# A change to a kernel

A Trainium2 kernel in raw Bass. Each change is traced through the code before it is run; then its result is given, and at the end why.

## The inputs

From the reference program:

~~~python
kernel_name = 'mk_prb_d1_jaxref_r8_7a434a'
_drawn_inputs = setup_inputs
def setup_inputs(seed: int=0):
    np.random.seed(seed)
    _w = jnp.asarray
    def _L0_attn_setup():
        import jax, jax.numpy as jnp
        import numpy as np
        B, N, D = (8, 128, 512)
        H = 8
        HEAD_DIM = D // H
        E = HEAD_DIM // H
        key = jax.random.key(seed)
        ks = jax.random.split(key, 7)
        s = 0.02
        return {'x': jax.random.normal(ks[0], (B, N, D), dtype=jnp.float32), 'Wqk_w': jax.random.normal(ks[1], (2 * HEAD_DIM, D), dtype=jnp.float32) * s, 'Wqk_b': jnp.zeros((2 * HEAD_DIM,), dtype=jnp.float32), 'Wv_w': jax.random.normal(ks[2], (HEAD_DIM, D), dtype=jnp.float32) * s, 'Wv_b': jnp.zeros((HEAD_DIM,), dtype=jnp.float32), 'Wo_w': jax.random.normal(ks[3], (D, HEAD_DIM), dtype=jnp.float32) * s, 'Wo_b': jnp.zeros((D,), dtype=jnp.float32)}
    _L0_attn_in = _L0_attn_setup()
    def _L0_ffn_setup():
        import jax, jax.numpy as jnp
        import numpy as np
        TOP_K = 2
        key = jax.random.key(seed)
        k0, k1, k2 = jax.random.split(key, 3)
        B, S, D, H, E = (4, 256, 512, 512, 8)
        sc = 1.0 / np.sqrt(D).astype(np.float32)
        x = jax.random.normal(k0, (B, S, D), dtype=jnp.float32)
        W_gate = jax.random.normal(k1, (D, E), dtype=jnp.float32) * sc
        b_gate = jnp.zeros((E,), dtype=jnp.float32)
        W_e = jax.random.normal(k2, (E, D, H), dtype=jnp.float32) * sc
        b_e = jnp.zeros((E, H), dtype=jnp.float32)
        return {'x': x, 'W_gate': W_gate, 'b_gate': b_gate, 'W_e': W_e, 'b_e': b_e}
    _L0_ffn_in = _L0_ffn_setup()
    _d = {'L0_attn_x': _L0_attn_in['x'], 'L0_attn_Wqk_w': _L0_attn_in['Wqk_w'], 'L0_attn_Wqk_b': _L0_attn_in['Wqk_b'], 'L0_attn_Wv_w': _L0_attn_in['Wv_w'], 'L0_attn_Wv_b': _L0_attn_in['Wv_b'], 'L0_attn_Wo_w': _L0_attn_in['Wo_w'], 'L0_attn_Wo_b': _L0_attn_in['Wo_b'], 'L0_ffn_W_gate': _L0_ffn_in['W_gate'], 'L0_ffn_b_gate': _L0_ffn_in['b_gate'], 'L0_ffn_W_e': _L0_ffn_in['W_e'], 'L0_ffn_b_e': _L0_ffn_in['b_e']}
    _x0 = _d['L0_attn_x']
    _d['L0_attn_x'] = jax.random.normal(jax.random.fold_in(jax.random.key(seed), 1), (4, 512, 512), dtype=_x0.dtype)
    del _x0
    return _d
def setup_inputs(seed=0):
    import zlib
    import numpy as np
    out = dict(_drawn_inputs(seed))
    spreads = {'L0_attn_Wqk_b': (0.0, 0.8),
     'L0_attn_Wv_b': (0.0, 0.8),
     'L0_attn_Wo_b': (0.0, 0.1),
     'L0_ffn_b_gate': (0.0, 0.1),
     'L0_ffn_b_e': (0.0, 0.1)}
    factors = {'L0_attn_Wqk_w': 8.0, 'L0_attn_Wv_w': 8.0, 'L0_attn_Wo_w': 8.0}
    for name, (base, spread) in spreads.items():
        noise = np.random.default_rng([zlib.crc32(name.encode()), seed]).standard_normal(out[name].shape)
        drawn = base * np.exp(spread * noise) if base else spread * noise
        out[name] = jnp.asarray(drawn.astype(out[name].dtype))
    for name, factor in factors.items():
        out[name] = (out[name] * factor).astype(out[name].dtype)
    return out
~~~

## The kernel

This version passes the check below. Parts that the changes do not touch are left out, as marked.

~~~python
from contextlib import ExitStack
import concourse.bass as bass
from concourse import mybir
F32 = mybir.dt.float32
F32R = mybir.dt.float32r
BF16 = mybir.dt.bfloat16
F16 = mybir.dt.float16
I32 = mybir.dt.int32
U32 = mybir.dt.uint32
ALU = mybir.AluOpType
ACT = mybir.ActivationFunctionType
AX = mybir.AxisListType
P = 128
B, N, D = 4, 512, 512
T = B * N
NT = T // P
KC = D // P
H, HE = 8, 8
HD = H * HE
G = 2
HG = H // G
NE, F = 8, 512
QT = N // P
NS = (2 * T + NE * (P - 1)) // P
NSE = NS + NS % 2
NC = 2 * NT
EPS = 1e-5
BY_128 = 1.5 * 2.0 ** 30
VC = HE + 1
V0 = 2 * HD
GC = V0 + H * VC
PW = GC + NE
RI = 6
RW = 5
RING = 3
GROUPS = ((0, 2), (2, 4), (4, 6), (6, 8), (8, 12), (12, 16))
RX = 14
XF = 12
LATE = 4
NW = 2 * LATE
SCALES_AT = {0: 4, 2: 5}
SPLIT_STEP = dict(zip((5, 7, 9, 11, 13, 15), range(NW - 2)))
W_STEP = {0: 0, 1: 1, 3: 2, 5: 3, 7: 4, 9: 5, 11: 6, 12: 7}
LATE_STEP = {13: (LATE,), 14: (LATE + 1,), 15: (LATE + 2, LATE + 3)}
TOPS_AT = {8: (0,), **{i: (2 * i - 17, 2 * i - 16) for i in range(9, NT)}}
AFTER = NE - 1
K_LAY, Q_LAY = (0, 1, 1, 1), (0, 2, 0, 2)
FREE_0, FREE_1 = NT, 2 * NT
SCORES_AT = 5, 21
FIRST_UNIT_AT = NS - 2
assert SCORES_AT[0] + H * QT // 2 <= SCORES_AT[1] and SCORES_AT[1] + H * QT // 2 <= FIRST_UNIT_AT
FIRST_HALF, HALVES = 2, 48
BY_ROWS = [(b, g) for b in range(B - 1) for g in range(G)]
def attention_and_experts(nc, x, wqk, bqk, wv, bv, wo, bo, wg, bg, we, be, out):
    x_rows = x.rearrange("b n d -> (b n) d")
    out_rows = out.rearrange("b n d -> (b n) d")
    xn_dram = nc.dram_tensor("xn_rows", (T, D), F32).ap()
    y_dram = nc.dram_tensor("expert_rows", (NS * P, F), F32).ap()
    ctx = ExitStack()
    with ctx:
        def sb(name, shape, dt, where=ctx):
            return where.enter_context(nc.sbuf_tensor(name, shape, dt))
        def sem(name):
            return ctx.enter_context(nc.semaphore(name))
        ident = sb("ident", [P, P], F32)
        ones = sb("ones", [P, P], BF16)
        const_era = ExitStack()
        before = sb("before", [P, P], BF16, const_era)
# ... lines 69 to 94 left out
        row_in = sb("row_in", [P, RI, D], F32, rows_era)
# ... lines 96 to 111 left out
        t_hi = sb("t_hi", [P, 2, D], F32R, turned_era)
        t_lo = sb("t_lo", [P, 2, D], F32R, turned_era)
# ... lines 114 to 153 left out
        ps_l = ctx.enter_context(nc.psum_tensor("ps_l", [P, 4, 512], F32))
        ps_r = ctx.enter_context(nc.psum_tensor("ps_r", [P, RING, 512], F32))
        ps_o = ctx.enter_context(nc.psum_tensor("ps_o", [P, 512], F32))
        ps_y, ps_t = ps_l[:, 0:2, :], ps_l[:, 2:4, :]
# ... lines 158 to 185 left out
        w_in = [sem(f"w_in{s}") for s in range(RW)]
        late_in = [sem(f"late_in{s}") for s in range(NE - LATE)]
        w_hi_made = sem("w_hi_made")
        w_lo_made = sem("w_lo_made")
        bias_e_in = [sem(f"bias_e_in{k}") for k in range(2)]
        mask_ready = sem("mask_ready")
        ramp_ready = sem("ramp_ready")
        counted = sem("counted")
        experts_known = sem("experts_known")
        hot_ready = sem("hot_ready")
        pairs_ready = sem("pairs_ready")
        values_hot = sem("values_hot")
        tokens_found = sem("tokens_found")
        gather_ready = sem("gather_ready")
        rows_in = [sem(f"rows_in{s}") for s in range(RI)]
        rows_turned = sem("rows_turned")
        rows_hi = sem("rows_hi")
        rows_lo = sem("rows_lo")
        y_made = sem("y_made")
        y_biased = sem("y_biased")
        y_done = sem("y_done")
        y_out = [sem(f"y_out{s}") for s in range(4)]
        k_laid = [sem(f"k_laid{b}") for b in range(B)]
        q_laid = [sem(f"q_laid{b}") for b in range(B)]
        misc_filled = sem("misc_filled")
        freed_by_act = sem("freed_by_act")
        freed_by_dve = sem("freed_by_dve")
        scores_ready = sem("scores_ready")
        max_laid = sem("max_laid")
        max_moved = sem("max_moved")
        logits_ready = sem("logits_ready")
        exp_done = sem("exp_done")
        pv_done = sem("pv_done")
        values_wide = sem("values_wide")
        o_kept = sem("o_kept")
        o_laid = sem("o_laid")
        acc_in = [sem(f"acc_in{i}") for i in range(NT)]
# ... lines 223 to 228 left out
        def first_values(b):
            return v_first[:, b - 1] if b else v_first_0[:]
        def second_values(b):
            return v_second[:, QT * (b - 1):QT * b] if b else v_second_0[:]
        def unit_jobs(b, u):
            plan = {(0, 2): [("max", 1, 1)], (0, 3): [("k", 3, 0)], (0, 4): [("k", 3, 1)], (0, 5): [("q", 3, 0)], (0, 7): [("q", 3, 1)],
                    (1, 0): [("max", 2, 0)], (2, 0): [("max", 2, 1)], (2, 5): [("max", 3, 0)], (3, 2): [("max", 3, 1)]}.get((b, u), [])
            if b == B - 1:
                return plan + {2: [("o", b - 1, 0)], 3: [("turn", b - 1, 0)], 4: [("out", b - 1, 0), ("out", b - 1, 1)],
                               5: [("out", b - 1, 2)], 6: [("out", b - 1, 3), ("o", b, 0)]}.get(u, [])
            last = {2: [("o", b - 1, 0)], 3: [("turn", b - 1, 0)], 4: [("out", b - 1, 0)], 5: [("out", b - 1, 1)],
                    6: [("out", b - 1, 2)], 7: [("out", b - 1, 3)]}.get(u, [])
            return plan + (last if b >= 1 else [])
        def tile_jobs(n):
            return {14: [("max", 0, 0)], 18: [("k", 1, 0), ("k", 1, 1)],
                    20: [("q", 1, 0), ("q", 1, 1)], 22: [("max", 0, 1)], 30: [("max", 1, 0)], 32: [("k", 2, 0), ("k", 2, 1)],
                    34: [("q", 2, 0), ("q", 2, 1)], FIRST_UNIT_AT: [("first", 0, j) for j in range(HG)]}.get(n, [])
        def batch_scores(b, first, count):
            return [("score", b, HG * (a // (HG * QT)) + a % HG, a // HG % QT) for a in range(first, first + count)]
        def tile_scores(n):
            for b in range(2):
                k = n - SCORES_AT[b]
                if 0 <= k < H * QT // 2 and k % 2 == 0:
                    return batch_scores(b, 2 * k, HG)
            return []
        def tile_maxima(n):
            for b in range(2):
                k = n - SCORES_AT[b]
                if 0 <= k < H * QT // 2:
                    return batch_scores(b, 2 * k, 2)
            return []
        def spread_scores():
            halves = [[] for t in range(2 * 2 * HG * B)]
            left = [("score", b, g * HG + j, i) for b in range(2, B) for g in range(G) for i in range(QT) for j in range(HG)]
            for k in range(HALVES):
                t = FIRST_HALF + k
                for n in range(2 * H * QT * k // HALVES, 2 * H * QT * (k + 1) // HALVES):
                    taken = [item[2] % HG for item in halves[t]] + [2 * (t % 2), 2 * (t % 2) + 1]
                    item = [item for item in left if item[2] % HG not in taken][0]
                    left.remove(item)
                    halves[t].append(item)
            return halves
        half_scores = spread_scores()
        TAIL = ("o", 0), ("o", 1), ("turn", 0), ("out", 0), ("turn", 1), ("out", 1), ("out", 2), ("out", 3)
        LAST = 2 * HG * B - 1
        query_halves = [slice(N // 2 * part, N // 2 * (part + 1)) for part in range(2)]
        ring = [("k", 0, 0), ("k", 0, 1), ("q", 0, 0), ("q", 0, 1)]
        for n in range(NS):
            ring += tile_scores(n) + tile_jobs(n)
        for b in range(B):
            for u in range(2 * HG):
                t = 2 * (2 * HG * b + u)
                ring += half_scores[t] + unit_jobs(b, u) + half_scores[t + 1]
        in_tiles = 4 + sum(len(tile_scores(n) + tile_jobs(n)) for n in range(NS))
        last_jobs = [job for u in range(HG, 2 * HG) for job in unit_jobs(B - 1, u)]
        in_bank = {item: n % (RING + 1) if n < in_tiles else (n - in_tiles) % RING for n, item in enumerate(ring)}
        in_bank |= {job: n % (RING - 1) for n, job in enumerate(last_jobs)}
        user_before = {item: [other for other in ring[:n] if in_bank[other] == in_bank[item]][-1:] for n, item in enumerate(ring)}
        KEPT = ("k", "q", "max", "turn", "first")
        score_no = {item: n for n, item in enumerate(item for item in ring if item[0] == "score")}
        misc_no = {item: n for n, item in enumerate(item for item in ring if item[0] != "score")}
        act_no = {item: n for n, item in enumerate(item for item in ring if item[0] in KEPT)}
        dve_no = {item: n for n, item in enumerate(item for item in ring if item[0] not in KEPT)}
        group_scores = {(b, g): [item for item in ring if item[0] == "score" and item[1] == b and item[2] // HG == g] for b in range(B) for g in range(G)}
        def ring_bank(item):
            return ps_r[:, in_bank[item], :] if in_bank[item] < RING else ps_o[:]
        def wait_kept(eng, item):
            if item[0] in KEPT:
                eng.wait_ge(freed_by_act, act_no[item] + 1)
            else:
                eng.wait_ge(freed_by_dve, dve_no[item] + 1)
        def wait_bank(eng, item):
            for other in user_before[item]:
                wait_kept(eng, other)
        def wait_moved(eng, b, g):
            eng.wait_ge(max_moved, 16 * 2 * QT * (G * b + g + 1))
        def wait_filled(eng, job):
            eng.wait_ge(misc_filled, misc_no[job] + 1)
        def wait_tail(eng, kind, part):
            eng.wait_ge(misc_filled, len(misc_no) + TAIL.index((kind, part)) + 1)
        def logit_pair(half):
            return (ps_t, ps_y)[half]
        def last_sums(part):
            return (ps_o[:], ps_r[:, RING - 1, :])[part]
        def tail_bank(i):
            return (ps_l[:, 2, :], ps_r[:, 2, :], ps_o[:], ps_l[:, 3, :])[i]
        def v_columns(ap):
            return ap[:, :, V0:GC].rearrange("p c (h e) -> p c h e", e=VC)
        ramp_ps, lower_ps = ps_t[:, 0, 0:NSE], ps_t[:, 0, NE * NE:2 * NE * NE].rearrange("p (e f) -> p e f", e=NE)
        pairs_ps, tokens_ps = ps_t[:, 0, P:2 * P], ps_t[:, 0, 3 * P + 2 * NC:3 * P + 3 * NC]
        ramp_pairs = pairs_ps.bitcast(F16).rearrange("p (c k) -> p c k", k=2)
        token_pairs = tokens_ps[:, 0:NC // 2].bitcast(F16).rearrange("p (j k) -> p j k", k=2)
        place = ps_t[:, 0, 2 * P:2 * P + NT * NE].rearrange("p (i e) -> p i e", e=NE)
        slot_f = ps_t[:, 0, 3 * P:3 * P + NC].rearrange("p (r i) -> p r i", r=2)
        assert NSE <= NE * NE and 2 * NE * NE <= P and NT * NE <= P and T <= 2 ** 11 and (NT - 2) % 2 == 0
        slot_t = ps_t[:, 0, 3 * P + NC:3 * P + 2 * NC].rearrange("p (r i) -> p r i", r=2)
        wp_ps = ps_r[:, 0:2, :].rearrange("p a (c n) -> p (a c) n", c=2)[:, :, 0:3 * HD]
        def x_buf(i):
            at = i % RX
            if at < RI:
                return row_in[:, at, :]
            return w_split[:, NE - 1, (at - RI) // KC, (at - RI) % KC, :].bitcast(F32)
        def x_landed(eng, i):
            eng.wait_ge(x_in[i % RX], 16 * (i // RX + 1))
        gate_ps = ps_y[:, 0, 0:KC * NE]
        gate_t = gate_ps.rearrange("p (e c) -> p c e", c=KC)
        wo_ps = ps_t[:, 1, :].rearrange("k (c p) -> k c p", c=KC)
        bias_ps = ps_y[:, 1, 0:PW]
        gate_raw = w_split[0:KC, NE - 2, 1, 0:2, :].bitcast(F32).rearrange("c a n -> c (a n)")
        bias_row = w_split[0:1, NE - 2, 1, 2, 0:PW].bitcast(F32)
        one_row = w_split[0:1, NE - 2, 1, 3, 0:P].bitcast(F32)
        def by_columns(w):
            return w[:].rearrange("k (p c) -> k c p", c=KC)
        def weight_buf(n):
            return w_split[:, NE - 2, 0, n, :].bitcast(F32)
        def norm_group(i):
            return [first <= i < end for first, end in GROUPS].index(True)
        def lay_out(eng, step, steps, b, which):
            s, first, hi_at, lo_at, laid = ((0, 0.0, (2, 10), 18, q_laid[b]) if which == "q" else
                                            (1, 1.0, (2, 18), 10, k_laid[b]))
            exact = proj[:, QT * b:QT * (b + 1), 0:2 * HD].rearrange("p i (h e s) -> p i h e s", e=HE, s=2)[:, :, :, :, s]
            heads = lay[(Q_LAY if which == "q" else K_LAY)[b]][:].rearrange("p i (h c) -> p i h c", c=32)
            for at in hi_at:
                eng.tensor_copy(heads[:, :, :, at:at + HE].bitcast(F32R), exact).then_inc(step, 1)
            eng.memset(heads[:, :, :, 0:2], first).then_inc(step, 1)
            steps[0] += 3
            eng.wait_ge(step, steps[0])
            eng.tensor_tensor(heads[:, :, :, lo_at:lo_at + HE], exact, heads[:, :, :, hi_at[0]:hi_at[0] + HE],
                              ALU.subtract).then_inc(laid, 1)
        block = ctx.enter_context(nc.Block())
        @block.sync
        def _(sp):
            def load_x(i):
                if i >= RX:
                    sp.wait_ge(xn_made, i - RX + 1)
                sp.dma_start(x_buf(i), x_rows[i * P:(i + 1) * P, :]).then_inc(x_in[i % RX], 16)
            def load_w(c):
                if c >= RW:
                    sp.wait_ge(w_hi_made, c - RW + 1)
                e, half = divmod(c, 2)
                src = we[e].rearrange("(c p) h -> p c h", p=P)[:, 2 * half:2 * half + 2, :]
                sp.dma_start(w_split[:, e, 1, 2 * half:2 * half + 2, :].bitcast(F32), src).then_inc(w_in[c % RW], 16)
            def load_late(e):
                if e == NE - 1:
                    sp.wait_ge(xn_made, RX)
                sp.dma_start(w_split[:, e, 1, :, :].bitcast(F32), we[e].rearrange("(c p) h -> p c h", p=P)).then_inc(late_in[e - LATE], 16)
# ... lines 375 to 385 left out
            def load_bias_e(k):
                es = slice(NE // 2 * k, NE // 2 * (k + 1))
                sp.dma_start(bias_e[:, es, :], be[es, :].rearrange("(a e) h -> a e h", a=1).to_broadcast([P, NE // 2, F])).then_inc(bias_e_in[k], 16)
            sp.wait_ge(projected, NT)
            sp.wait_ge(proj_kept, NT)
            load_bias_e(0)
            sp.wait_ge(rows_turned, 2)
            load_bias_e(1)
            def move_max(b, g):
                if (b, g) != (0, 0):
                    sp.wait_ge(max_moved, 16 * 2 * QT * (G * b + g))
                wait_kept(sp, ("max", b, g))
                for s in range(2):
                    for i in range(QT):
                        rows = slice((s * QT + i) * HG, (s * QT + i + 1) * HG)
                        sp.dma_start(q_t[b][s:P:32, g, i * P:(i + 1) * P].bitcast(F32), max_rows[rows, g, :].bitcast(F32)).then_inc(max_moved, 16)
            MOVES_AT = {15: (0, 0), 23: (0, 1), 31: (1, 0)}
# ... lines 403 to 407 left out
            def load_acc(i):
                sp.dma_start(acc[:, i, :], x_rows[i * P:(i + 1) * P, :]).then_inc(acc_in[i], 16)
            def store(i):
                if i < NT - QT:
                    wait_kept(sp, ("out", i // QT, i % QT))
                elif i < NT - 1:
                    sp.wait_ge(res_made, i - (NT - QT) + 1)
                else:
                    sp.wait_ge(last_made, 1)
                sp.dma_start(out_rows[i * P:(i + 1) * P, :], res[:, i % 4, :]).then_inc(res_out[i % 4], 16)
# ... lines 418 to 431 left out
        def _(pool):
            steps = [0]
            def link(ins):
                steps[0] += 1
                ins.then_inc(pool_step, 1)
                pool.wait_ge(pool_step, steps[0])
# ... lines 438 to 450 left out
            def root(g):
                ts = slice(*GROUPS[g])
                pool.wait_ge(var_ready, g + 1)
                link(pool.tensor_scalar(small[:, 0, ts], mv[:, ts, 1], EPS, None, ALU.add))
                pool.tensor_tensor(small[:, 2, ts], small[:, 0, ts], small[:, 4, ts], ALU.pow).then_inc(root_ready, 1)
            def pool_scales(g):
                ts = slice(*GROUPS[g])
                mean, d, r, a, s = mv[:, ts, 0], small[:, 0, ts], small[:, 2, ts], small[:, 1, ts], small[:, 3, ts]
                pool.wait_ge(var_ready, g + 1)
                link(pool.tensor_scalar(d, mv[:, ts, 1], EPS, None, ALU.add))
                link(pool.tensor_tensor(r, d, small[:, 4, ts], ALU.pow))
                link(pool.tensor_tensor(a, r, d, ALU.mult))
                link(pool.tensor_tensor(d, a, r, ALU.mult))
                link(pool.tensor_scalar(a, d, 0.5, -1.5, ALU.mult, ALU.add))
                link(pool.tensor_tensor(s, a, r, ALU.mult))
                pool.tensor_tensor(small[:, 6, ts], mean, s, ALU.mult).then_inc(norm_ready, 1)
                pool.tensor_scalar(small[:, 5, ts], s, -1.0, None, ALU.mult).then_inc(norm_ready, 1)
            def low_half(c):
                e, half = divmod(c, 2)
                pool.wait_ge(w_in[c % RW], 16 * (c // RW + 1))
                pool.wait_ge(w_hi_made, c + 1)
                cs = slice(2 * half, 2 * half + 2)
                pool.tensor_tensor(w_split[:, e, 1, cs, :], w_split[:, e, 1, cs, :].bitcast(F32), w_split[:, e, 0, cs, :].bitcast(F32),
                                   ALU.subtract).then_inc(w_lo_made, 1)
            for w in (wp_hi, wp_lo):
                pool.memset(v_columns(w[:])[:, :, :, HE].bitcast(F32), 0.0).then_inc(sums_ready, 1)
# ... lines 477 to 484 left out
            pool.tensor_copy(weight_buf(2).rearrange("p (c r k) -> p c r k", c=KC, r=2),
                             weight_buf(3)[:, 0:KC * HD].rearrange("p (c k) -> p c k", c=KC).unsqueeze(2).to_broadcast([P, KC, 2, HD])).then_inc(wo_doubled, 1)
            pool.wait_ge(consts_ready, 6)
            pool.tensor_copy(ramp_2[:], ramp[:].unsqueeze(2).to_broadcast([P, P, 2])).then_inc(pairs_ready, 1)
# ... lines 489 to 505 left out
            def gather(n):
                if n >= RI:
                    pool.wait_ge(rows_turned, n - RI + 1)
                pool.indirect_dma_start(row_in[:, n % RI, :], None, xn_dram,
                                        bass.IndirectOffsetOnAxis(ap=gather_i[:, n:n + 1], axis=0)).then_inc(rows_in[n % RI], 16)
            for n in range(RI):
                if n == 3:
# ... lines 513 to 516 left out
            def widen(b):
                tiles = slice(QT * b, QT * (b + 1))
                heads = proj[:, tiles, V0:GC].rearrange("p i (g j e) -> p i g j e", g=G, e=VC)
                pool.tensor_copy(first_values(b)[:, :, 0:VC], heads[:, 0, 0]).then_inc(values_wide, 1)
                pool.tensor_copy(second_values(b)[:, :, :, VC:2 * VC], heads[:, :, 1]).then_inc(values_wide, 1)
# ... lines 522 to 554 left out
            def add_rows(i, r):
                if r == 0:
                    pool.wait_ge(acc_in[i], 16)
                else:
                    pool.wait_ge(y_added[i], 16)
                pool.indirect_dma_start(acc[:, i, :], None, y_dram,
                                        bass.IndirectOffsetOnAxis(ap=slots_i[:, r, i:i + 1], axis=0),
                                        compute_op=ALU.add).then_inc(y_added[i], 16)
# ... lines 563 to 570 left out
        def _(act):
            def row(ap):
                return ap.rearrange("(a d) -> a d", a=1).to_broadcast([P, ap.shape[0]])
# ... lines 574 to 578 left out
            def one(ap):
                return ap.rearrange("(a d) -> a d", a=1)
            act.dma_start(bias_row[:, 0:2 * HD], one(bqk)).then_inc(biases_in, 16)
            act.dma_start(bias_row[:, V0:GC].rearrange("p (h e) -> p h e", e=VC)[:, :, 0:HE], one(bv).rearrange("a (h e) -> a h e", e=HE)).then_inc(biases_in, 16)
            act.dma_start(bias_row[:, GC:PW], one(bg)).then_inc(biases_in, 16)
            act.dma_start(weight_buf(3)[:, 0:KC * HD], wo.rearrange("(p c) k -> p (c k)", c=KC)).then_inc(wo_in, 16)
            def split_w(c):
                e, half = divmod(c, 2)
                if c < NW:
                    act.wait_ge(w_in[c % RW], 16 * (c // RW + 1))
                else:
                    act.wait_ge(late_in[e - LATE], 16)
                act.activation(w_split[:, e, 0, 2 * half:2 * half + 2, :], w_split[:, e, 1, 2 * half:2 * half + 2, :].bitcast(F32),
                               ACT.Copy).then_inc(w_hi_made, 1)
            def hi(i):
                act.wait_ge(turned, i + 1)
                if i >= 2:
                    act.wait_ge(projected, i - 1)
                act.activation(t_hi[:, i % 2, :], ps_t[:, i % 2, :], ACT.Copy).then_inc(hi_made, 1)
            def projection_halves():
                act.wait_ge(weights_turned, 1)
                act.activation(wp_hi[:, :, 0:V0], wp_ps[:, :, 0:V0], ACT.Copy).then_inc(weights_split, 1)
                act.activation(v_columns(wp_hi[:])[:, :, :, 0:HE], wp_ps[:, :, V0:3 * HD].rearrange("p c (h e) -> p c h e", e=HE),
                               ACT.Copy).then_inc(weights_split, 1)
            for i in range(NT):
                act.wait_ge(norm_ready, 2 * (norm_group(i) + 1))
# ... lines 605 to 612 left out
                if i == 1:
                    act.wait_ge(gate_turned, 1)
                    act.activation(wp_hi[:, :, GC:PW], gate_t, ACT.Copy).then_inc(weights_split, 1)
                if i >= 1:
                    hi(i - 1)
                if i == 1:
                    act.wait_ge(bias_spread, 1)
                    act.activation(bias_p[:], bias_ps, ACT.Copy).then_inc(bias_kept, 1)
                if i == 2:
                    act.dma_start(bias_o[:], row(bo)).then_inc(bias_o_in, 16)
                if i in SPLIT_STEP:
                    split_w(SPLIT_STEP[i])
            hi(NT - 1)
            act.wait_ge(consts_ready, 6)
            act.wait_ge(lo_made, NT - 1)
            act.wait_ge(pairs_ready, 2)
            act.activation(ramp_ps, ramp[:, 0:NSE], ACT.Copy).then_inc(ramp_ready, 1)
            act.activation(pairs_ps, ramp_2[:].rearrange("p c k -> p (c k)").bitcast(F32), ACT.Copy).then_inc(ramp_ready, 1)
            act.activation(tokens_ps[:, 0:NC // 2], token_2[:].rearrange("p r i -> p (r i)").bitcast(F32), ACT.Copy).then_inc(ramp_ready, 1)
            act.activation(lower_ps, lower[:], ACT.Copy).then_inc(ramp_ready, 1)
            for c in range(NW - 2, NW):
                split_w(c)
            act.wait_ge(bias_o_in, 16)
            act.activation(bias_o[:], bias_o[:], ACT.Copy, scale=0.5).then_inc(half_bias, 1)
            act.wait_ge(wo_turned, 1)
            act.activation(by_columns(wo_hi), wo_ps, ACT.Copy).then_inc(wo_split, 1)
            for c in range(NW, NW + 4):
                split_w(c)
            def rows_high(n):
                act.wait_ge(rows_turned, n + 1)
                if n >= 2:
                    act.wait_ge(y_made, n - 1)
                act.activation(t_hi[:, n % 2, :], ps_t[:, n % 2, :], ACT.Copy).then_inc(rows_hi, 1)
            def relu(n):
                act.wait_ge(y_biased, n + 1)
                act.activation(row_mid[:, n % 4, :], row_mid[:, n % 4, :], ACT.Relu, scale=0.5).then_inc(y_relu, 1)
            def keep(kind, b, g):
                job = (kind, b, g)
                wait_filled(act, job)
                if kind == "first":
                    act.wait_ge(y_made, FREE_1)
                    act.activation(probs[:, 0, g, :], ring_bank(job), ACT.Exp).then_inc(freed_by_act, 1)
                    return
                if kind == "k":
                    if b == 2:
                        act.wait_ge(y_made, FREE_1)
                    dst = k_t[b][:, g, :]
                elif kind == "q" or kind == "max" and (b, g) not in BY_ROWS:
                    dst = q_t[b][:, g, :]
                elif kind == "max":
                    if b >= 1:
                        wait_moved(act, b - 1, g)
                    act.activation(max_rows[:, g, :], ring_bank(job)[0:2 * QT * HG, 0:P], ACT.Copy).then_inc(freed_by_act, 1)
                    return
                else:
                    if b >= 1:
                        wait_filled(act, ("out", b - 1, QT - 1))
                    dst = o_t[:]
                act.activation(dst, ring_bank(job), ACT.Copy).then_inc(freed_by_act, 1)
            def exponentials(n, half):
                act.wait_ge(logits_ready, 2 * n + half - 1)
                if n == 1:
                    act.wait_ge(y_made, NS)
                if half == 0 and n >= 2:
                    act.wait_ge(pv_done, n - 1)
                for cs in query_halves if (n, half) == (LAST, 1) else [slice(0, N)]:
                    act.activation(probs[:, n % 2, 2 * half:2 * half + 2, cs], logit_pair(half)[:, :, cs], ACT.Exp).then_inc(exp_done, 1)
# ... lines 680 to 696 left out
            def keep_o(units):
                act.wait_ge(pv_done, units)
                b = (units - 1) // (2 * HG)
                if b >= 1:
                    wait_filled(act, ("o", b - 1, 0))
                act.activation(o_sum[:, 0, :], ps_o[:], ACT.Copy).then_inc(o_kept, 1)
            for b in range(B):
                for u in range(2 * HG):
# ... lines 705 to 714 left out
            for part in range(2):
                act.wait_ge(pv_done, LAST + 1 + part)
                act.activation(o_sum[:, 1, query_halves[part]], last_sums(part)[:, query_halves[part]], ACT.Copy).then_inc(o_kept, 1)
            wait_filled(act, ("out", B - 2, QT - 1))
            for part in range(2):
                wait_tail(act, "turn", part)
                act.activation(o_t[:, query_halves[part]], ps_y[:, part, query_halves[part]], ACT.Copy).then_inc(o_kept, 1)
            act.wait_ge(res_out[(NT - 1) % 4], 16 * ((NT - 1) // 4))
            wait_tail(act, "out", QT - 1)
            act.activation(res[:, (NT - 1) % 4, :], tail_bank(QT - 1), ACT.Copy).then_inc(last_made, 1)
        @block.vector
        def _(dve):
            steps = [0]
            def link(ins):
                steps[0] += 1
                ins.then_inc(dve_step, 1)
                dve.wait_ge(dve_step, steps[0])
            def moments(i):
                x_landed(dve, i)
                link(dve.bn_stats(stats[:, i % 4, :], x_buf(i)))
                dve.bn_aggr(mv[:, i, :], stats[:, i % 4, :]).then_inc(dve_step, 1)
                steps[0] += 1
            def variance(g):
                ts = slice(*GROUPS[g])
                dve.wait_ge(dve_step, steps[0])
                dve.tensor_scalar(ps_o[:, ts], mv[:, ts, 1], EPS, None, ALU.add).then_inc(var_ready, 1)
            ENDS = {end - 1 for first, end in GROUPS[2:]}
            def later_moments(i):
                x_landed(dve, i)
                link(dve.bn_stats(stats[:, i % 4, :], x_buf(i)))
                dve.bn_aggr(mv[:, i, :], stats[:, i % 4, :]).then_inc(var_ready if i in ENDS else dve_step, 1)
                steps[0] += i not in ENDS
            def scales(g):
                ts = slice(*GROUPS[g])
                r, mean = small[:, 2, ts], mv[:, ts, 0]
                d, a, c, s = (ps_o[:, k * NT:(k + 1) * NT][:, ts] for k in range(4))
                dve.wait_ge(var_ready, g + 1)
                dve.wait_ge(root_ready, g + 1)
                link(dve.scalar_tensor_tensor(out=a, in0=r, scalar=-0.5, in1=d, op0=ALU.mult, op1=ALU.mult))
                link(dve.scalar_tensor_tensor(out=c, in0=r, scalar=1.0, in1=a, op0=ALU.mult, op1=ALU.mult))
                link(dve.scalar_tensor_tensor(out=s, in0=c, scalar=1.5, in1=r, op0=ALU.add, op1=ALU.mult))
                dve.scalar_tensor_tensor(out=small[:, 6, ts], in0=mean, scalar=-1.0, in1=s,
                                         op0=ALU.mult, op1=ALU.mult).then_inc(norm_ready, 1)
                dve.tensor_copy(small[:, 5, ts], s).then_inc(norm_ready, 1)
            def low(i):
                dve.wait_ge(hi_made, i + 1)
                if i >= 2:
                    dve.wait_ge(projected, i - 1)
                dve.tensor_tensor(t_lo[:, i % 2, :], ps_t[:, i % 2, :], t_hi[:, i % 2, :].bitcast(F32),
                                  ALU.subtract).then_inc(lo_made, 1)
            def keep_proj(i):
                dve.wait_ge(projected, i + 1)
                if i == 0:
                    dve.wait_ge(bias_kept, 1)
                dve.tensor_tensor(proj[:, i, :], ps_y[:, i % 2, 0:PW], bias_p[:], ALU.add).then_inc(proj_kept, 1)
            def top(i):
                dve.wait_ge(proj_kept, i + 1)
                logits = proj[:, i, GC:PW]
                link(dve.max(top_v[:, i, :], logits))
                dve.max_index(top_i[:, i, :], top_v[:, i, :], logits).then_inc(dve_step, 1)
                steps[0] += 1
# ... lines 776 to 784 left out
            dve.wait_ge(weights_split, 2)
            dve.tensor_tensor(wp_lo[:, :, 0:V0], wp_ps[:, :, 0:V0], wp_hi[:, :, 0:V0].bitcast(F32), ALU.subtract).then_inc(weights_split, 1)
            dve.tensor_tensor(v_columns(wp_lo[:])[:, :, :, 0:HE], wp_ps[:, :, V0:3 * HD].rearrange("p c (h e) -> p c h e", e=HE),
                              v_columns(wp_hi[:])[:, :, :, 0:HE].bitcast(F32), ALU.subtract).then_inc(weights_split, 1)
            dve.wait_ge(weights_split, 5)
            dve.tensor_tensor(wp_lo[:, :, GC:PW], gate_t, wp_hi[:, :, GC:PW].bitcast(F32),
                              ALU.subtract).then_inc(weights_split, 1)
            scales(1)
            ahead = {0: (5, 6), 1: (7, 8)}
# ... lines 794 to 803 left out
            def choose(first, end, chosen):
                ts = slice(first, end)
                dve.wait_ge(dve_step, steps[0])
                link(dve.tensor_copy(top_f[:, :, ts], top_i[:, ts, 0:2].rearrange("p i r -> p r i")))
                link(dve.tensor_tensor(pick[:, :, ts], ramp[:, 0:NE].unsqueeze(1).unsqueeze(1).to_broadcast([P, 2, end - first, NE]),
                                       top_f[:, :, ts].unsqueeze(3).to_broadcast([P, 2, end - first, NE]), ALU.is_equal))
                dve.tensor_reduce(chosen, pick[:, :, ts].rearrange("p r i e -> p i e r"), AX.X, ALU.max).then_inc(mask_ready, 1)
# ... lines 811 to 842 left out
            link(dve.scalar_tensor_tensor(out=ecol[:, 2, :], in0=ecol[:, 1, :], scalar=-BY_128, in1=ecol[:, 0, :], op0=ALU.add, op1=ALU.add))
            link(dve.tensor_scalar(ecol[:, 3, :], ecol[:, 2, :], 1.0 / P, None, ALU.mult))
            dve.tensor_copy(slots_i[:], slot_f).then_inc(dve_step, 1)
            steps[0] += 1
            link(dve.tensor_tensor(te_cmp[:], ecol[:, 3:4, :].to_broadcast([P, NS, NE]),
                                   ramp_ps[:, 0:NS].unsqueeze(2).to_broadcast([P, NS, NE]), ALU.is_le))
            link(dve.tensor_reduce(te_f[:], te_cmp[:], AX.X, ALU.add))
            dve.tensor_scalar(expert_i[:], te_f[:], float(NE - 1), None, ALU.min).then_inc(experts_known, 1)
            def late_low(c):
                e, half = divmod(c, 2)
                dve.wait_ge(late_in[e - LATE], 16)
                dve.wait_ge(w_hi_made, c + 1)
                cs = slice(2 * half, 2 * half + 2)
                dve.tensor_tensor(w_split[:, e, 1, cs, :], w_split[:, e, 1, cs, :].bitcast(F32), w_split[:, e, 0, cs, :].bitcast(F32),
                                  ALU.subtract).then_inc(w_lo_made, 1)
            dve.wait_ge(wo_split, 1)
            dve.tensor_tensor(by_columns(wo_lo), wo_ps, by_columns(wo_hi).bitcast(F32), ALU.subtract).then_inc(wo_split, 1)
            def rows_low(n):
                dve.wait_ge(rows_hi, n + 1)
                dve.tensor_tensor(t_lo[:, n % 2, :], ps_t[:, n % 2, :], t_hi[:, n % 2, :].bitcast(F32),
                                  ALU.subtract).then_inc(rows_lo, 1)
            for c in range(NW, NW + 2):
                late_low(c)
            dve.wait_ge(experts_known, 1)
            def maximum(item):
                kind, b, h, i = item
                dve.wait_ge(scores_ready, score_no[item] + 1)
                if b >= 2 and item == group_scores[b, 0][0]:
                    dve.wait_ge(max_laid, 2 * (b - 1))
                dve.tensor_reduce(row_max[:, b % 2, h, i:i + 1], ring_bank(item), AX.X, ALU.max).then_inc(freed_by_dve, 1)
            def lay_max(b, g):
                wait_kept(dve, group_scores[b, g][-1])
                mx = row_max[:, b % 2, HG * g:HG * (g + 1), :].rearrange("p h i -> p i h")
                if (b, g) in BY_ROWS:
                    if b >= 1:
                        wait_filled(dve, ("max", b - 1, g))
                    high, rest = max_cols[:, g, 0], max_cols[:, g, 1]
                else:
                    dve.wait_ge(q_laid[b], 1)
                    heads = lay[Q_LAY[b]][:].rearrange("p i (h c) -> p i h c", c=32)[:, :, HG * g:HG * (g + 1), :]
                    high, rest = heads[:, :, :, 0], heads[:, :, :, 1]
                link(dve.tensor_scalar(high.bitcast(F32R), mx, -1.0, None, ALU.mult))
                dve.scalar_tensor_tensor(out=rest, in0=mx, scalar=-1.0, in1=high, op0=ALU.mult, op1=ALU.subtract).then_inc(max_laid, 1)
            for n in range(NS + 1):
                if n < NS:
# ... lines 888 to 907 left out
            def lay_sums(bank, ts):
                count = ts.stop - ts.start
                sums = bank.rearrange("p (i j c) -> p i j c", j=HG, c=32)[:, ts, :, 0:G * VC].rearrange("p i j (g e) -> p i j g e", g=G)
                exact = o_exact[:, ts].rearrange("p i (g j e) -> p i g j e", g=G, e=HE)
                link(dve.reciprocal(o_inv[:, ts], sums[:, :, :, :, HE]))
                link(dve.tensor_tensor(exact[:, :, 0], sums[:, :, :, 0, 0:HE],
                                       o_inv[:, ts, :, 0].unsqueeze(3).to_broadcast([P, count, HG, HE]), ALU.mult))
                return dve.tensor_tensor(exact[:, :, 1], sums[:, :, :, 1, 0:HE],
                                         o_inv[:, ts, :, 1].unsqueeze(3).to_broadcast([P, count, HG, HE]), ALU.mult)
            def lay_both(b):
                job = ("o", b, 0)
                wait_filled(dve, job)
                if b >= 1:
                    wait_filled(dve, ("turn", b - 1, 0))
                lay_sums(ring_bank(job), slice(0, QT)).then_inc(freed_by_dve, 1)
                wait_kept(dve, job)
                link(dve.tensor_copy(o_tok[:, :, 0:HD].bitcast(F32R), o_exact[:]))
                dve.tensor_tensor(o_tok[:, :, HD:2 * HD], o_exact[:], o_tok[:, :, 0:HD], ALU.subtract).then_inc(o_laid, 1)
            def lay_o(b, g):
                job = ("o", b, g)
# ... lines 928 to 937 left out
                dve.tensor_tensor(o_tok[:, :, HD + g * HG * HE:HD + (g + 1) * HG * HE], o_exact[:, :, cs],
                                  o_tok[:, :, cs], ALU.subtract).then_inc(o_laid, 1)
            def result(b, i):
                n = QT * b + i
                job = ("out", b, i)
                dve.wait_ge(y_added[n], 32)
                if n >= 4:
                    dve.wait_ge(res_out[n % 4], 16 * (n // 4))
                wait_filled(dve, job)
                dve.tensor_tensor(res[:, n % 4, :], ring_bank(job), acc[:, n, :], ALU.add).then_inc(freed_by_dve, 1)
            def serve(jobs):
                for kind, b, g in jobs:
                    if kind == "o":
                        if b < B - 1:
                            lay_both(b)
                        else:
                            lay_o(b, g)
                    elif kind == "out":
                        result(b, g)
# ... lines 957 to 965 left out
            def lay_half(piece):
                wait_tail(dve, "o", piece)
                tiles = range(QT // 2 * piece, QT // 2 * (piece + 1))
                ts = slice(tiles[0], tiles[-1] + 1)
                cs = slice(HG * HE, 2 * HG * HE)
                sums = ps_r[:, piece, :].rearrange("p (i j c) -> p i j c", j=HG, c=32)
                exact = o_exact[:, :, cs].rearrange("p i (j e) -> p i j e", e=HE)
                link(dve.reciprocal(o_inv[:, ts, :, 0], sums[:, ts, :, HE]))
                link(dve.tensor_tensor(exact[:, ts], sums[:, ts, :, 0:HE], o_inv[:, ts, :, 0].unsqueeze(3).to_broadcast([P, QT // 2, HG, HE]), ALU.mult))
                link(dve.tensor_copy(o_tok[:, ts, cs].bitcast(F32R), o_exact[:, ts, cs]))
                dve.tensor_tensor(o_tok[:, ts, HD + HG * HE:HD + 2 * HG * HE], o_exact[:, ts, cs], o_tok[:, ts, cs],
                                  ALU.subtract).then_inc(o_laid, 1)
            for piece in range(2):
                lay_half(piece)
# ... lines 980 to 986 left out
        def _(pe):
            def unread_ones(count):
                for _ in range(count):
                    pe.matmul(ps_r[:, 2, :], ones[:], ones[:].unsqueeze(1).to_broadcast([P, KC, P]), start=True, stop=True)
# ... lines 991 to 1005 left out
            def turn(i):
                pe.wait_ge(xn_made, i + 1)
                if i >= 2:
                    pe.wait_ge(lo_made, i - 1)
                for c in range(KC):
                    mm = pe.transpose(ps_t[:, i % 2, c * P:(c + 1) * P], row_mid[:, i % 4, c * P:(c + 1) * P], ident[:])
                mm.then_inc(turned, 1)
# ... lines 1013 to 1065 left out
            def scores(item):
                kind, b, h, i = item
                g, rows = h // HG, slice(32 * (h % HG), 32 * (h % HG) + 32)
                if item == group_scores[b, g][0]:
                    wait_kept(pe, ("k", b, g))
                    wait_kept(pe, ("q", b, g))
                wait_bank(pe, item)
                pe.matmul(ring_bank(item), q_t[b][rows, g, i * P:(i + 1) * P], k_t[b][rows, g, :], start=True, stop=True).then_inc(scores_ready, 1)
            def first_logits(job):
                rows = slice(32 * job[2], 32 * job[2] + 32)
                wait_moved(pe, 0, 0)
                wait_bank(pe, job)
                pe.matmul(ring_bank(job), k_t[0][rows, 0, 0:P], q_t[0][rows, 0, :], start=True, stop=True).then_inc(misc_filled, 1)
            def logits(b, u, half):
# ... lines 1080 to 1085 left out
                else:
                    pe.wait_ge(rows_lo, NS)
                if kt == 0 and half == 0:
                    if (b, g) in BY_ROWS:
# ... lines 1090 to 1097 left out
            def values(b, u):
# ... lines 1099 to 1104 left out
                if n == 0:
                    wait_kept(pe, [item for item in ring if in_bank[item] == RING][-1])
                elif u == 0 or (b, u) == (B - 1, HG):
                    pe.wait_ge(o_kept, b + u // HG)
                both = b < B - 1
                if u == 0 and both:
                    pe.wait_ge(values_wide, 2 * (b + 3 if b else 2))
                by_halves = (b, g) == (B - 1, G - 1)
                if by_halves and kt == 0:
                    wait_kept(pe, [item for item in ring if in_bank[item] == RING - 1][-1])
                for part, cs in enumerate(query_halves if by_halves else [slice(0, N)]):
                    if n == LAST and part == 1:
# ... lines 1117 to 1128 left out
            def last_rows(part):
                pe.wait_ge(y_added[NT - 1], 32)
                pe.wait_ge(exp_done, 2 * LAST - 1)
                cs = query_halves[part]
                pe.matmul(tail_bank(QT - 1)[:, cs], ident[:], acc[:, NT - 1, cs], start=(part == 0), stop=False)
            def unread(count, columns=D, bank=ps_r[:, 2, :]):
                for _ in range(count):
                    pe.matmul(bank[:, 0:columns], ones[:], ones[:].unsqueeze(1).to_broadcast([P, columns // P, P]), start=True, stop=True)
# ... lines 1137 to 1153 left out
            unread(12)
            for job in ring[0:2]:
                fill(*job)
            unread(1)
            pe.wait_ge(values_hot, 1)
            for c in range(NC):
                g, r, k = c // 4, c // 2 % 2, c % 2
                if c % 4 == 0:
                    pe.wait_ge(hot_ready, g + 1)
                j = r * NT // 2 + g
                mm = pe.matmul(ps_y[:, 1, 0:NSE], hot_row[:, j, :, k], hot_val[:, j, :, k], start=(c == 0), stop=(c == NC - 1))
            mm.then_inc(tokens_found, 1)
            for job in ring[2:4]:
                fill(*job)
            unread(10, D, ps_y[:, 0, :])
            def turn_rows(n):
                pe.wait_ge(rows_in[n % RI], 16 * (n // RI + 1))
                if n >= 2:
                    pe.wait_ge(rows_lo, n - 1)
                elif n == 1:
                    pe.wait_ge(wo_split, 2)
                for c in range(KC):
                    mm = pe.transpose(ps_t[:, n % 2, c * P:(c + 1) * P], row_in[:, n % RI, c * P:(c + 1) * P], ident[:])
                mm.then_inc(rows_turned, 1)
            pe.wait_ge(experts_known, 1)
            turn_rows(0)
            for n in range(NS):
                last = max(1, min(n, NE - 1))
                e = pe.value_load(expert_i[0:1, n:n + 1], min_val=0, max_val=last)
                if n + 1 < NS:
                    turn_rows(n + 1)
                pe.wait_ge(rows_hi, n + 1)
                pe.wait_ge(rows_lo, n + 1)
                if n >= 2:
                    pe.wait_ge(y_biased, n - 1)
                if n < NE:
                    pe.wait_ge(w_hi_made, 2 * (n + 1))
                    pe.wait_ge(w_lo_made, 2 * (n + 1))
                k = 0
                for c in range(KC):
                    ks = slice(c * P, (c + 1) * P)
                    for a, w in ((t_hi, 0), (t_hi, 1), (t_lo, 0)):
                        rhs = w_split[:, 0:last + 1, w, c, :][:, bass.ds(e, 1), :].rearrange("p a h -> p (a h)")
                        mm = pe.matmul(ps_y[:, n % 2, :], a[:, n % 2, ks], rhs, start=(k == 0), stop=(k == 3 * KC - 1))
                        k += 1
                mm.then_inc(y_made, 1)
                for item in tile_scores(n):
                    scores(item)
                for job in tile_jobs(n):
                    if job[0] == "first":
                        first_logits(job)
                    else:
                        fill(*job)
            for b in range(B):
                for u in range(2 * HG):
                    n = 2 * HG * b + u
                    if n == 0:
                        continue
                    logits(b, u, 0)
                    for item in half_scores[2 * n]:
# ... lines 1214 to 1252 left out
_INS = ['L0_attn_x', 'L0_attn_Wqk_w', 'L0_attn_Wqk_b', 'L0_attn_Wv_w', 'L0_attn_Wv_b', 'L0_attn_Wo_w', 'L0_attn_Wo_b',
        'L0_ffn_W_gate', 'L0_ffn_b_gate', 'L0_ffn_W_e', 'L0_ffn_b_e']
_OUTS = [((B, N, D), 'float32')]
def kernel(**inputs):
# ... lines 1257 to 1262 left out
    for name in _INS:
        a = _np.ascontiguousarray(inputs[name])
        arrays[f"in_{name}_dram"] = a
        args.append(nc.dram_tensor(f"in_{name}_dram", a.shape, _mybir.dt.from_np(a.dtype), kind="ExternalInput").ap())
    for i, (shape, dtype) in enumerate(_OUTS):
        dt = _mybir.dt.from_np(_np.dtype(dtype))
        args.append(nc.dram_tensor(f"out_{i}_dram", shape, dt, kind="ExternalOutput").ap())
# ... lines 1270 to 1273 left out
~~~

## The check

Each version is built for the chip and then run in the instruction-level simulator with its race detector on. The run must end, and the outputs must be finite and agree with the reference within bounds. A version can fail by a data race, a semaphore race, a deadlock, NaN or inf, wrong values, a read of memory that it has not written, or a refusal by the build. The simulator fills memory that was never written with NaN and refuses most reads of bytes that still belong to an earlier tile.

## Change 1, to the kernel above

~~~diff
--- before.py
+++ after.py
@@ -201,6 +201,9 @@
         rows_turned = sem("rows_turned")
         rows_hi = sem("rows_hi")
         rows_lo = sem("rows_lo")
+        half_turned = sem("half_turned")
+        half_hi = sem("half_hi")
+        half_lo = sem("half_lo")
         y_made = sem("y_made")
         y_biased = sem("y_biased")
         y_done = sem("y_done")
@@ -639,6 +642,12 @@
             for c in range(NW, NW + 4):
                 split_w(c)
             def rows_high(n):
+                if n == 0:
+                    act.wait_ge(half_turned, 1)
+                    act.activation(t_hi[:, 0, 0:D // 2], ps_t[:, 0, 0:D // 2], ACT.Copy).then_inc(half_hi, 1)
+                    act.wait_ge(rows_turned, 1)
+                    act.activation(t_hi[:, 0, D // 2:D], ps_t[:, 0, D // 2:D], ACT.Copy).then_inc(rows_hi, 1)
+                    return
                 act.wait_ge(rows_turned, n + 1)
                 if n >= 2:
                     act.wait_ge(y_made, n - 1)
@@ -858,6 +867,14 @@
             dve.wait_ge(wo_split, 1)
             dve.tensor_tensor(by_columns(wo_lo), wo_ps, by_columns(wo_hi).bitcast(F32), ALU.subtract).then_inc(wo_split, 1)
             def rows_low(n):
+                if n == 0:
+                    dve.wait_ge(half_hi, 1)
+                    dve.tensor_tensor(t_lo[:, 0, 0:D // 2], ps_t[:, 0, 0:D // 2], t_hi[:, 0, 0:D // 2].bitcast(F32),
+                                      ALU.subtract).then_inc(half_lo, 1)
+                    dve.wait_ge(rows_hi, 1)
+                    dve.tensor_tensor(t_lo[:, 0, D // 2:D], ps_t[:, 0, D // 2:D], t_hi[:, 0, D // 2:D].bitcast(F32),
+                                      ALU.subtract).then_inc(rows_lo, 1)
+                    return
                 dve.wait_ge(rows_hi, n + 1)
                 dve.tensor_tensor(t_lo[:, n % 2, :], ps_t[:, n % 2, :], t_hi[:, n % 2, :].bitcast(F32),
                                   ALU.subtract).then_inc(rows_lo, 1)
@@ -1174,16 +1191,22 @@
                     pe.wait_ge(wo_split, 2)
                 for c in range(KC):
                     mm = pe.transpose(ps_t[:, n % 2, c * P:(c + 1) * P], row_in[:, n % RI, c * P:(c + 1) * P], ident[:])
+                    if n == 0 and c == KC // 2 - 1:
+                        mm.then_inc(half_turned, 1)
                 mm.then_inc(rows_turned, 1)
             pe.wait_ge(experts_known, 1)
             turn_rows(0)
             for n in range(NS):
                 last = max(1, min(n, NE - 1))
                 e = pe.value_load(expert_i[0:1, n:n + 1], min_val=0, max_val=last)
-                if n + 1 < NS:
+                if 0 < n < NS - 1:
                     turn_rows(n + 1)
-                pe.wait_ge(rows_hi, n + 1)
-                pe.wait_ge(rows_lo, n + 1)
+                if n == 0:
+                    pe.wait_ge(half_hi, 1)
+                    pe.wait_ge(half_lo, 1)
+                else:
+                    pe.wait_ge(rows_hi, n + 1)
+                    pe.wait_ge(rows_lo, n + 1)
                 if n >= 2:
                     pe.wait_ge(y_biased, n - 1)
                 if n < NE:
@@ -1192,6 +1215,10 @@
                 k = 0
                 for c in range(KC):
                     ks = slice(c * P, (c + 1) * P)
+                    if n == 0 and c == KC // 2:
+                        turn_rows(1)
+                        pe.wait_ge(rows_hi, 1)
+                        pe.wait_ge(rows_lo, 1)
                     for a, w in ((t_hi, 0), (t_hi, 1), (t_lo, 0)):
                         rhs = w_split[:, 0:last + 1, w, c, :][:, bass.ds(e, 1), :].rearrange("p a h -> p (a h)")
                         mm = pe.matmul(ps_y[:, n % 2, :], a[:, n % 2, ks], rhs, start=(k == 0), stop=(k == 3 * KC - 1))
~~~

### Trace

1. Hunks in order.
- Semaphores: adds `half_turned`, `half_hi` and `half_lo`.
- `rows_high` (ScalarE), n == 0: two activations, columns 0:256 and 256:512, from `ps_t[:, 0, ...]` to `t_hi[:, 0, ...]`. The first waits on `half_turned` and increments `half_hi`; the second waits on `rows_turned` and increments `rows_hi`.
- `rows_low` (VectorE), n == 0: two subtractions over the same column halves, waiting on `half_hi` then `rows_hi`, incrementing `half_lo` then `rows_lo`.
- `turn_rows`: the c == 1 transpose of row tile 0 increments `half_turned`.
- TensorE loop: trip 0 no longer calls `turn_rows(1)` at its head and waits on `half_hi` and `half_lo` instead.
- Matmul loop: at n == 0, c == 2 it calls `turn_rows(1)` and then waits on `rows_hi` and `rows_lo`.

2. Banks first. `ps_l` is `[P, 4, 512]` fp32, so each index on dim 1 is 512 * 4 = 2048 bytes, one bank. `ps_t` is `ps_l[:, 2:4, :]`, so `ps_t[:, 0, :]` is exactly one bank. Columns 0:256 and 256:512 are two halves of that same bank, on all 128 partitions, hence all four quadrants.

3. Semaphore values for tile 0. The transposes run c = 0, 1, 2, 3. c = 1 gives `half_turned` = 1 and c = 3 gives `rows_turned` = 1. ScalarE gives `half_hi` = 1, then `rows_hi` = 1. VectorE gives `half_lo` = 1, then `rows_lo` = 1. Tile 1 uses `rows_turned` >= 2, `rows_hi` >= 2 and `rows_lo` >= 2, as before. Each new semaphore is incremented once, by one instruction, so no wait can be met by a different increment.

4. Can the new order lock up? TensorE in trip 0 waits on `half_hi`, which needs only `half_turned`, incremented in `turn_rows(0)` before the loop. `half_lo` needs `half_hi`. At c == 2, `turn_rows(1)` needs `rows_in[1]` at 16 and `wo_split` at 2; VectorE issues the `wo_split` subtraction ahead of its row work. `rows_hi` and `rows_lo` at 1 need only `rows_turned` = 1, already issued. On the printed lines there is no cycle.

5. Is row tile 1 still turned exactly once? Trip 0 fails `0 < n < NS - 1` and turns tile 1 inside the matmul loop. Trip 1 turns tile 2, a middle trip n turns n + 1, and trip NS - 2 turns tile NS - 1. Trip NS - 1 turns nothing. The count agrees with the original.

6. Are the matmul operands ready? For n = 0 and c = 0, 1, `ks` covers 0:128 and 128:256, the columns covered by `half_hi` and `half_lo`. For c = 2, 3 the reads of 256:512 follow `pe.wait_ge(rows_hi, 1)` and `pe.wait_ge(rows_lo, 1)`. Accumulation is in `ps_y[:, 0, :]`, with start at k == 0 and stop at k == 11. The interposed transposes go to `ps_t[:, 1, :]`, another bank, and leave that accumulation intact. Their previous tenant `wo_ps` is released by `wo_split` >= 2. Values are therefore sound by data flow alone.

7. Is `t_hi[:, 0, :]` free when the first activation runs? As `t_hi` it was last read by the projection of tile 14, issued on TensorE well before `turn_rows(0)`. TensorE matmuls complete in program order, so `half_turned` covers those reads. The activation and subtraction forms are those of the full-width versions with narrower slices; operand legality raises nothing new.

8. Now the bank question: what does TensorE do while ScalarE makes the first half? The increment is on the c == 1 transpose:
`if n == 0 and c == KC // 2 - 1: mm.then_inc(half_turned, 1)`.
No wait stands between that and c = 2 and c = 3, which write `ps_t[:, 0, 256:384]` and `ps_t[:, 0, 384:512]`. ScalarE, after `act.wait_ge(half_turned, 1)`, reads `ps_t[:, 0, 0:D // 2]`. Nothing orders that read against the c = 2 and c = 3 writes: TensorE does not wait for `half_hi` until trip 0 of the loop, after all four transposes are issued. The bytes are disjoint but the bank and quadrants are one. The Trainium skill's page "PSUM — Partial Sum Buffer" states that two engines on the same bank × quadrant at once raise a collision error, disjoint columns included, and that the guard must be by bank rather than address.

9. Does a second pair exist? After its first activation ScalarE waits only for `rows_turned` >= 1, then reads `ps_t[:, 0, 256:512]`. VectorE, released by `half_hi` = 1, reads `ps_t[:, 0, 0:256]`. No wait on `half_lo` appears in the ScalarE branch, so these two reads are unordered in one bank. The same PSUM page counts reads against reads between two engines as collisions. Both become ready near the completion of the first activation, since the remaining transposes are probably done by then; an overlap is very likely.

10. VectorE's first read against the c = 2, 3 transposes is also unordered: `half_hi` follows from `half_turned`, not from `rows_turned`. For contrast, the original `rows_high(0)` waited for `rows_turned` = 1, after all four transposes, and `rows_low(0)` waited for `rows_hi` = 1, after the only activation. All three engines took turns in the bank; the split removes both handovers. For tiles n >= 1 the old chain remains, with tile n + 1 in the other bank.

11. Could a left-out line close this? The functions `rows_high`, `rows_low` and `turn_rows` are printed whole, and any wait around their calls lies outside the pairs c = 1 to c = 3 and first activation to second activation. An unseen wait between them is impossible within each function. VectorE could be held up by an unseen wait before calling `rows_low(0)`, which might separate the second pair in time; it would not order the TensorE and ScalarE pair unless ScalarE also waited for something after `rows_turned`. Only `split_w` calls precede the ScalarE side in print, and the call itself lies in omitted lines or just after; late arrival there would mask timing but would not create an order.

12. Weighing: deadlock, miscounted semaphores, unwritten operands and the interrupted accumulation all close. What stands is an unordered use of PSUM bank `ps_t[:, 0, :]`, first by c = 2, 3 transposes against the ScalarE read of the lower half, then by ScalarE and VectorE reads of opposite halves. The forecast is a PSUM bank conflict reported as a data race. The remaining doubt is whether the check looks at disjoint columns in a bank.

Verdict before the run: it fails with a data race (chance of passing: 10 in 100).

### Result

The version failed with a data race.

~~~text
PsumBankConflict: PSUM bank conflict (core 0): Activation READ(ps_l) and the earlier PE WRITE(ps_l) both use PSUM bank 2, partitions 0-31, and nothing orders them: the earlier instruction is PE instruction #386 and engine Activation is only synchronized with PE instructions through #384.
Prior Instruction I-3498 :  PE Matmult out=[dt.float32@ps_l_set+1408:[[2048, 128], [1, 128]]] in=[dt.float32@ident_set:[[128, 128], [1, 128]], dt.float32@row_in_set+384:[[3072, 128], [1, 128]]] start_tensor_calc=True stop_tensor_calc=True is_transpose=True tile_size=(128, 128) tile_position=(0, 0)  update:S[rows_turned]++1
Current Instruction I-1049 : ACT Activation wait:S[half_turned]>=1 out=[dt.float32r@t_hi_set:[[1024, 128], [1, 256]]] in=[dt.float32@ps_l_set+1024:[[2048, 128], [1, 256]], 0, 1, 0] func=ActivationFunctionType.Copy  update:S[half_hi]++1
~~~

## Trying a fix

Step 8 found it: PE #386, at `ps_l` +1408, is the c = 3 transpose, and the `half_turned` wait covers only #384, c = 1. Both use bank 2. Moving columns 256:512 to `ps_t[:, 1, :]` also parts step 9's reads.

~~~diff
--- before.py
+++ after.py
@@ -647,5 +647,5 @@
                     act.activation(t_hi[:, 0, 0:D // 2], ps_t[:, 0, 0:D // 2], ACT.Copy).then_inc(half_hi, 1)
                     act.wait_ge(rows_turned, 1)
-                    act.activation(t_hi[:, 0, D // 2:D], ps_t[:, 0, D // 2:D], ACT.Copy).then_inc(rows_hi, 1)
+                    act.activation(t_hi[:, 0, D // 2:D], ps_t[:, 1, D // 2:D], ACT.Copy).then_inc(rows_hi, 1)
                     return
                 act.wait_ge(rows_turned, n + 1)
@@ -873,5 +873,5 @@
                                       ALU.subtract).then_inc(half_lo, 1)
                     dve.wait_ge(rows_hi, 1)
-                    dve.tensor_tensor(t_lo[:, 0, D // 2:D], ps_t[:, 0, D // 2:D], t_hi[:, 0, D // 2:D].bitcast(F32),
+                    dve.tensor_tensor(t_lo[:, 0, D // 2:D], ps_t[:, 1, D // 2:D], t_hi[:, 0, D // 2:D].bitcast(F32),
                                       ALU.subtract).then_inc(rows_lo, 1)
                     return
@@ -1191,5 +1191,8 @@
                     pe.wait_ge(wo_split, 2)
                 for c in range(KC):
-                    mm = pe.transpose(ps_t[:, n % 2, c * P:(c + 1) * P], row_in[:, n % RI, c * P:(c + 1) * P], ident[:])
+                    if n == 0 and c == KC // 2:
+                        pe.wait_ge(wo_split, 2)
+                    at = 1 if n == 0 and c >= KC // 2 else n % 2
+                    mm = pe.transpose(ps_t[:, at, c * P:(c + 1) * P], row_in[:, n % RI, c * P:(c + 1) * P], ident[:])
                     if n == 0 and c == KC // 2 - 1:
                         mm.then_inc(half_turned, 1)
@@ -1217,7 +1220,7 @@
                     ks = slice(c * P, (c + 1) * P)
                     if n == 0 and c == KC // 2:
-                        turn_rows(1)
                         pe.wait_ge(rows_hi, 1)
                         pe.wait_ge(rows_lo, 1)
+                        turn_rows(1)
                     for a, w in ((t_hi, 0), (t_hi, 1), (t_lo, 0)):
                         rhs = w_split[:, 0:last + 1, w, c, :][:, bass.ds(e, 1), :].rearrange("p a h -> p (a h)")
~~~

The halves now lie in two banks. `wo_split` at 2 frees the second before c = 2, and `rows_lo` at 1 frees it before `turn_rows(1)`; `half_lo` frees the first before tile 2. No semaphore count changes. The earlier `wo_split` wait depends on no row tile in print, so a deadlock is unlikely; the left-out ScalarE and VectorE call order is the remaining risk. Chance of passing: 88 in 100.

The patched version passed the check.

The run confirms the cure: with the halves in two banks, the reported pair shares none, and the `wo_split` and `rows_lo` waits order reuse of the second. It proves no hunk alone, and the patched version was not run on a chip. The early first half stays. Given up are c = 2's freedom from `wo_split`, and the overlap of `turn_rows(1)` with ScalarE's and VectorE's work on the second half.

## Why change 1 failed

The deciding rule is on the Trainium skill's PSUM page: order accesses of two engines by bank × quadrant, not by address. Before the change, the wait on `rows_turned` kept ScalarE out of the bank until all four transposes were done, and the wait on `rows_hi` kept VectorE out until ScalarE had finished.

A chip would be exposed as well. The PSUM page measures a TensorE write that overlaps a ScalarE read as a collision even at disjoint columns: the run ends with status 1004, and the colliding read mostly gets wrong data. Whether they overlap here was not run.

The trace in hindsight. The forecast was right, by the right cause. Step 8 decided it. One side remark is false. Step 11 says "Only `split_w` calls precede the ScalarE side in print", but the ramp copies, the `bias_o` scaling and the `wo_hi` activation are printed there too. Nothing rests on it. The second fault, step 9's ScalarE and VectorE reads, was real by the code. It is absent from the patched version and was not reported. Step 7 leaned on the projection matmuls, whose lines are left out. The result settles the last doubt: the checker objects to disjoint columns in one bank.

To carry over. When a PSUM stage of one bank is split into halves with an early semaphore, check every pair of engines that share a quadrant of that bank, since disjoint columns do not separate them. Look at the writes issued after the early increment, and at reads by two engines of opposite halves.
